# A change to a kernel

A Trainium2 kernel in raw Bass. Each change is traced through the code before it is run; then its result is given, and at the end why.

## The inputs

The reference program's inputs, by name, type and shape:

~~~text
x: float32 [1, 256, 256, 128]
L0_conv_mask: float32 [1, 256, 256]
L0_conv_ln_w: float32 [128]
L0_conv_ln_b: float32 [128]
L0_conv_w_tri: float32 [128, 4]
L0_conv_w_q: float32 [128, 128]
L0_conv_w_k: float32 [128, 128]
L0_conv_w_v: float32 [128, 128]
L0_conv_w_g: float32 [128, 128]
L0_conv_b_g: float32 [128]
L0_conv_w_o: float32 [128, 128]
L0_conv_b_o: float32 [128]
L1_conv_in_proj_w: float32 [512, 128]
L1_conv_conv_w: float32 [256, 1, 3, 3]
L1_conv_conv_b: float32 [256]
L1_conv_x_proj_w: float32 [4, 40, 256]
L1_conv_dt_projs_w: float32 [4, 256, 8]
L1_conv_dt_projs_b: float32 [4, 256]
L1_conv_A_logs: float32 [1024, 16]
L1_conv_Ds: float32 [1024]
L1_conv_ln_w: float32 [256]
L1_conv_ln_b: float32 [256]
L1_conv_out_proj_w: float32 [128, 256]
~~~

## The kernel

This version passes the check below. Parts that the changes do not touch are left out, as marked.

~~~python
from contextlib import ExitStack
import concourse.bass as bass
from concourse import mybir
P = 128
ALU = mybir.AluOpType
ACT = mybir.ActivationFunctionType
F32 = mybir.dt.float32
BF16 = mybir.dt.bfloat16
def wait(eng, sem, value):
    if not (isinstance(value, int) and value <= 0):
        eng.wait_ge(sem, value)
def turns(n, h, more=0):
    return (n - h) * 8 + 16 * more
def layer0(nc, T, N):
    HD, NH = 32, 4
    NT = N // P
# ... lines 17 to 20 left out
    with ExitStack() as ctx:
        def sb(name, shape, dt=F32):
            return ctx.enter_context(nc.sbuf_tensor(name, shape, dt))
# ... lines 24 to 34 left out
        with ExitStack() as c:
            CH, TOK = 2 * N // P, P
            xin = c.enter_context(nc.sbuf_tensor("xin", [P, 2, TOK, P], F32))
            st = c.enter_context(nc.sbuf_tensor("gst", [P, 32, CH, 6], F32))
            mvg = c.enter_context(nc.sbuf_tensor("mvg", [P, 32, 2], F32))
# ... lines 40 to 49 left out
            with nc.Block() as block:
                @block.sync
                def _(sp):
                    for k in range(CH):
                        wait(sp, s_red, k - 1)
# ... lines 55 to 61 left out
                def _(dve):
                    nc.vector.memset(mean_w[:], 1.0 / P)
                    nc.vector.memset(eps0[:], 1e-5)
                    for k in range(CH):
                        dve.wait_ge(s_x[k % 2], turns(k, k % 2, 1))
                        for gr in range(32):
                            last = nc.vector.bn_stats(st[:, gr, k], xin[:, k % 2, :, 4 * gr:4 * gr + 4])
                        last.then_inc(s_red, 1)
                    dve.wait_ge(s_red, CH)
                    for gr in range(32):
                        last = nc.vector.bn_aggr(mvg[:, gr], st[:, gr])
                    last.then_inc(s_v, 1)
# ... lines 74 to 78 left out
                    nc.vector.tensor_tensor(dev[:], dev[:], dev[:], ALU.mult).then_inc(s_v, 1)
# ... lines 80 to 95 left out
        with ExitStack() as c:
# ... lines 97 to 100 left out
            xh = c.enter_context(nc.sbuf_tensor("xh", [P, BUFS, W2, P], F32))
            bs = c.enter_context(nc.sbuf_tensor("bs", [P, BUFS, W2, 6], F32))
            mv0 = c.enter_context(nc.sbuf_tensor("mv0", [P, BUFS, W2, 2], F32))
            sd = c.enter_context(nc.sbuf_tensor("sd", [P, BUFS, W2], F32))
# ... lines 105 to 110 left out
            pt = c.enter_context(nc.psum_tensor("pt", [P, 2, 512], F32))
# ... lines 112 to 142 left out
            with nc.Block() as block:
                @block.sync
                def _(sp):
                    sp.dma_start(wtri[:], T["w_tri"], allow_slow_non_contiguous=True).then_inc(s_w, 16)
                    sp.dma_start(mk[:], T["mask"][0].rearrange("(a p) n -> p a n", p=P)).then_inc(s_w, 16)
                    def load(n, h):
                        wait(sp, s_gn, n * 2 - 7)
                        src = x_rows[bass.ds(2 * n, 2)] if not isinstance(n, int) else x_rows[2 * n:2 * n + 2]
                        sp.dma_start(xt[:, h], src.rearrange("r (a p) c -> p (r a) c", p=P)).then_inc(s_x[h], 16)
                    def store_xn(n, h):
                        sp.wait_ge(s_xo, n + 1)
                        sp.dma_start(xnT[n] if isinstance(n, int) else xnT[bass.ds(n, 1)].rearrange("o p t -> (o p) t"), xo[:, h]).then_inc(s_so[h], 16)
# ... lines 155 to 176 left out
                def _(pool):
                    def turn(n, h, stages):
# ... lines 179 to 181 left out
                        wait(pool, s_t, n - 3)
                        nc.gpsimd.tensor_tensor(xh[:, h], xt[:, h], gmx[:].unsqueeze(1).to_broadcast([P, W2, P]), ALU.subtract).then_inc(s_gn, 1)
                        pool.wait_ge(s_gn, n * 2 + 1)
                        nc.gpsimd.tensor_tensor(xh[:, h], xh[:, h], grx[:].unsqueeze(1).to_broadcast([P, W2, P]), ALU.mult).then_inc(s_gn, 1)
                    pairs(pool, turn)
                @block.vector
                def _(dve):
                    dve.wait_ge(s_w, 32)
                    nc.vector.tensor_scalar(mk[:], mk[:], 1.0, 1e9, ALU.subtract, ALU.mult).then_inc(s_m, 1)
# ... lines 191 to 200 left out
                    def turn(t, h, stages):
                        m = (h - 1) % BUFS
                        if "new" in stages:
                            dve.wait_ge(s_gn, t * 2 + 2)
                            for a in range(W2):
                                last = nc.vector.bn_stats(bs[:, h, a], xh[:, h, a])
                            last.then_inc(s_bn, 1)
# ... lines 208 to 210 left out
                        if "new" in stages:
                            dve.wait_ge(s_bn, t * 2 + 1)
                            nc.vector.memset(held0[:], 0.0)
                            for a in range(W2):
                                last = nc.vector.bn_aggr(mv0[:, h, a], bs[:, h, a])
                            last.then_inc(s_bn, 1)
                        if "mid" in stages:
                            dve.wait_ge(s_rc, t)
                            for a in range(W2):
                                last = nc.vector.tensor_scalar(xh[:, m, a], xh[:, m, a], mv0[:, m, a, 0:1], sd[:, m, a:a + 1],
                                                               ALU.subtract, ALU.mult)
                            last.then_inc(s_ln, 1)
                    pairs(dve, turn)
                @block.scalar
                def _(act):
                    def turn(t, h, stages):
# ... lines 227 to 229 left out
                        if "end" in stages:
                            n, e = t - 2, (h - 2) % BUFS
                            act.wait_ge(s_b, n + 1)
                            wait(act, s_st[e], dmas(n, e))
                            nc.scalar.copy(tr[:, e], pb[:, h % 2]).then_inc(s_tr, 1)
                        if "mid" in stages:
                            n, m = t - 1, (h - 1) % BUFS
                            act.wait_ge(s_t, n + 1)
                            wait(act, s_so[m], dmas(n, m))
# ... lines 239 to 241 left out
                def _(pe):
                    pe.wait_ge(s_w, 32)
                    def turn(t, h, stages):
                        if "end" in stages:
                            pe.wait_ge(s_xo, t - 1)
                            wait(pe, s_tr, t - 3)
                            pe.matmul(pb[:, h % 2], wtri[:], xo[:, (h - 2) % BUFS], start=True, stop=True).then_inc(s_b, 1)
                        if "mid" in stages:
                            m = (h - 1) % BUFS
                            pe.wait_ge(s_ln, t)
                            wait(pe, s_xo, t - 2)
                            for a in range(W2):
                                mm = pe.transpose(pt[:, m % 2, a * P:(a + 1) * P], xh[:, m, a], ident0[:])
                            mm.then_inc(s_t, 1)
                    pairs(pe, turn)
        with ExitStack() as c:
            def sc(name, shape, dt=F32):
                return c.enter_context(nc.sbuf_tensor(name, shape, dt))
            def sem(name):
                return c.enter_context(nc.semaphore(name))
# ... lines 262 to 287 left out
            banks = c.enter_context(nc.psum_tensor("banks", [P, 8, 512], F32))
# ... lines 289 to 321 left out
            with nc.Block() as block:
                @block.sync
                def _(sp):
# ... lines 325 to 329 left out
                    sp.dma_start(bg[:], T["b_g"].partition_broadcast(P)).then_inc(s_w, 16)
# ... lines 331 to 338 left out
                    def turn(r, h, stages):
                        if isinstance(r, int) and r == 0:
                            load_row(0, 0)
                        if "new" in stages and not (isinstance(r, int) and r == N - 1):
                            wait(sp, s_sc, r * NH)
# ... lines 344 to 353 left out
                def _(pe):
                    pe.wait_ge(s_w, 16 * 8)
                    pe.wait_ge(s_ini, 1)
                    def project(r, h):
                        pe.wait_ge(s_xn[h], turns(r, h, 1))
                        wait(pe, s_qe, r)
                        for k in range(2):
                            mm = pe.matmul(ps_qk[:, k * N:(k + 1) * N], wqk[:, k], xn[:, h], start=True, stop=True)
                        mm.then_inc(s_qk, 1)
                        wait(pe, s_ve, r * 2)
                        for a in range(NT):
                            mm = pe.matmul(ps_vg[:, a * 256:(a + 1) * 256], xn[:, h, a * P:(a + 1) * P],
                                           wvg[:].rearrange("p k c -> p (k c)"), start=True, stop=True)
                        mm.then_inc(s_vg, 1)
                    def turned(r, h):
                        for d in range(NH):
                            pe.wait_ge(s_ex, r * NH + (d + 1))
                            for k in range(NT):
                                for a in range(NT):
                                    mm = pe.transpose(banks[:, 2 + d, (k * NT + a) * P:(k * NT + a + 1) * P],
                                                      ss[:, h, d, a, k * P:(k + 1) * P], ident0[:])
                            mm.then_inc(s_tf, 1)
                    def sums(r, h, d):
                        if d == 0:
                            wait(pe, s_gs, r)
                            pe.wait_ge(s_ve, r * 2 + 1)
                        pe.wait_ge(s_ta if d % 2 else s_tv, r * 2 + (d // 2 + 1))
                        for k in range(NT):
                            mm = pe.matmul(ps_o[HD * d:HD * d + HD, 0:N], vv[:, h, k, HD * d:HD * d + HD], pT[:, d, k],
                                           start=(k == 0), stop=(k == NT - 1))
                        if d == NH - 1:
                            mm.then_inc(s_o, 1)
                    def scores(r, h, d):
# ... lines 387 to 389 left out
                        wait(pe, s_ta if d % 2 else s_tv, r * 2 + (d // 2 - 1))
                        for a in range(NT):
# ... lines 392 to 394 left out
                            mm = pe.matmul(dst, ones3[HD * d:HD * d + 3], mrow[HD * d:HD * d + 3, h], start=False, stop=True)
                        mm.then_inc(s_sc, 1)
                    def turn_factors(r):
                        pe.wait_ge(s_dn, r * 2 + 2)
                        wait(pe, s_xe, r - 1)
                        for a in range(NT):
                            mm = pe.transpose(ps_x[:, a * P:(a + 1) * P], den[:, a].rearrange("p h d -> p (h d)"), ident0[:])
                        mm.then_inc(s_gt, 1)
                    def output(r, h):
                        pe.wait_ge(s_gs, r + 1)
                        pe.wait_ge(s_xr[h], turns(r, h, 1))
                        pe.wait_ge(s_fc, min(r + 2, N) if isinstance(r, int) else r + 2)
                        wait(pe, s_xe, r)
                        for a in range(NT):
                            dst = ps_x[:, N + a * P:N + (a + 1) * P]
                            pe.matmul(dst, wo0[:], goT[:, h, a * P:(a + 1) * P], start=True, stop=False)
                            mm = pe.matmul(dst, xr[:, h, a], ident0[:], start=False, stop=True)
                        mm.then_inc(s_xf, 1)
# ... lines 413 to 432 left out
                def _(act):
                    def turn(r, h, stages):
                        if "new" in stages:
                            act.wait_ge(s_qk, r + 1)
                            wait(act, s_sc, r * NH - NH)
# ... lines 438 to 441 left out
                        if "mid" in stages:
                            for d in (1, 3):
                                act.wait_ge(s_tf, r * NH + (d + 1 - NH))
                                wait(act, s_o, r - 1)
                                nc.scalar.copy(pT[:, d].rearrange("p k n -> p (k n)"), banks[:, 2 + d]).then_inc(s_ta, 1)
                        for d in range(NH):
                            if "mid" in stages and d == 1:
                                act.wait_ge(s_gt, r)
                                wait(act, s_gs, r - 1)
                                nc.scalar.copy(fT[:], ps_x[:, 0:N]).then_inc(s_fc, 1)
                            if "new" in stages:
                                act.wait_ge(s_nm, r * NH + (d + 1))
                                for a in range(NT):
                                    last = nc.scalar.activation(ss[:, h, d, a], ss[:, h, d, a], ACT.Exp, bias=nmx[:, h, d, a:a + 1],
                                                                accum_out=se[:, h, a, d:d + 1])
                                last.then_inc(s_ex, 1)
                        if "end" in stages:
                            act.wait_ge(s_xf, r - 1)
                            wait(act, s_out[h], turns(r - 2, h))
                            wait(act, s_bn, r - 3)
# ... lines 462 to 466 left out
                def _(dve):
# ... lines 468 to 470 left out
                    def factors(r, h):
                        dve.wait_ge(s_ex, r * NH + NH)
                        dve.wait_ge(s_ge, r + 1)
                        wait(dve, s_gt, r)
                        nc.vector.scalar_tensor_tensor(out=den[:].rearrange("p a h d -> p (a h) d"),
                                                       in0=ge[:, h].rearrange("p a (h d) -> p (a h) d", h=NH), scalar=1.0,
                                                       in1=se[:, h].rearrange("p a h -> p (a h)").unsqueeze(2).to_broadcast([P, NT * NH, HD]),
                                                       op0=ALU.add, op1=ALU.mult).then_inc(s_dn, 1)
                        dve.wait_ge(s_dn, r * 2 + 1)
                        nc.vector.reciprocal(den[:], den[:]).then_inc(s_dn, 1)
                    def gated(r, h):
                        dve.wait_ge(s_o, r + 1)
                        dve.wait_ge(s_fc, r + 1)
                        wait(dve, s_xf, r - 1)
                        nc.vector.tensor_tensor(goT[:, h], ps_o[:, 0:N], fT[:], ALU.mult).then_inc(s_gs, 1)
                    def turn(r, h, stages):
                        if "new" in stages:
# ... lines 488 to 490 left out
                            nc.vector.tensor_tensor(ge[:, h], vg[:, :, 1], bg[:].unsqueeze(1).to_broadcast([P, NT, P]), ALU.add).then_inc(s_ve, 1)
                        if "mid" in stages:
                            for d in (0, 2):
                                dve.wait_ge(s_tf, r * NH + (d + 1 - NH))
                                wait(dve, s_o, r - 1)
                                nc.vector.tensor_copy(pT[:, d].rearrange("p k n -> p (k n)"), banks[:, 2 + d]).then_inc(s_tv, 1)
                            factors(r - 1, 1 - h)
                        if "new" in stages:
                            for d in range(NH):
                                dve.wait_ge(s_sc, r * NH + (d + 1))
                                nc.vector.memset(held1[:, NH * h + d:NH * h + d + 1], 0.0)
                                for a in range(NT):
                                    last = nc.vector.tensor_tensor_reduce(ss[:, h, d, a], banks[:, 2 + d, a * N:(a + 1) * N], tri[:, a, d],
                                                                          1.0, -3.0e38, ALU.add, ALU.max, mx[:, h, d, a:a + 1])
                                last.then_inc(s_sm, 1)
# ... lines 506 to 515 left out
                    def minus(r, h, d):
                        dve.wait_ge(s_sm, r * NH + (d + 1))
                        nc.vector.tensor_scalar(nmx[:, h, d], mx[:, h, d], -1.0, None, ALU.mult).then_inc(s_nm, 1)
# ... lines 519 to 526 left out
                    nc.vector.tensor_tensor(dv[:], dv[:], dv[:], ALU.mult).then_inc(s_f, 1)
# ... lines 528 to 532 left out
        with ExitStack() as c:
# ... lines 534 to 549 left out
            with nc.Block() as block:
                @block.sync
                def _(sp):
# ... lines 553 to 555 left out
                    def step(k, h):
                        wait(sp, s_n, k - 1)
# ... lines 558 to 569 left out
                def _(dve):
# ... lines 571 to 573 left out
                    def step(k, h):
                        dve.wait_ge(s_x[h], turns(k, h, 1))
                        wait(dve, s_o[h], turns(k, h))
                        nc.vector.tensor_scalar(xb[:, h, :, 1:N + 1], xa[:, h], gm[:], gs[:], ALU.subtract, ALU.mult).then_inc(s_n, 1)
                    chunks(dve, step)
def layer1(nc, T, H, W):
    NB_ROW = W // 32
    NB = (H // 16) * NB_ROW
    KS = (0, 2, 1, 3)
# ... lines 583 to 588 stand in the diff
        def sem(name):
            return ctx.enter_context(nc.semaphore(name))
        dA = ctx.enter_context(nc.psum_tensor("dA", [P, 2, 2, 512], F32))
        yps = ctx.enter_context(nc.psum_tensor("yps", [P, 4, 256], F32))
        cps = ctx.enter_context(nc.psum_tensor("cps", [P, 512], F32))
        misc = ctx.enter_context(nc.psum_tensor("misc", [P, 512], F32))
# ... lines 595 to 597 left out
        selc = sb("selc", [96, NST, P], BF16)
# ... lines 599 to 605 left out
        aneg = sb("aneg", [P, 4, 2, NST])
# ... lines 607 to 614 left out
        xc = sb("xc", [P, 2, 4, P])
        xcT = sb("xcT", [P, 4, 2 * P])
        xs = sb("xs", [P, 2, 2, 512])
        xdbl = sb("xdbl", [104, 2, 512])
        part = sb("part", [96, 2, 512], BF16)
# ... lines 620 to 634 stand in the diff
        rstd = sb("rstd", [P, 4])
        held = sb("held", [P, 1])
        g = sb("g", [P, 2, 512])
        x1 = sb("x1", [P, 2, 8, 32])
        x1w = sb("x1w", [P, 512])
        outt = sb("outt", [P, 4, P])
        bscr = nc.dram_tensor("l1_bscr", [2, NST, 512], F32, kind="Internal").ap()
        with ExitStack() as c2:
            def sb2(name, shape, dt=F32):
# ... lines 644 to 654 stand in the diff
            s_ld2 = c2.enter_context(nc.semaphore("s_ld2"))
            s_zero = c2.enter_context(nc.semaphore("s_zero1"))
            s_v = c2.enter_context(nc.semaphore("s_v1"))
            s_scaled = c2.enter_context(nc.semaphore("s_scaled"))
            s_tp = c2.enter_context(nc.semaphore("s_tp1"))
            s_cp = c2.enter_context(nc.semaphore("s_cp1"))
            s_a = c2.enter_context(nc.semaphore("s_a1"))
            with nc.Block() as block:
                @block.sync
                def _(sp):
                    loads = [
# ... lines 666 to 668 left out
                        (xpw, T["x_proj_w"].rearrange("k c d -> c k d")),
# ... lines 670 to 678 left out
                        (selF, T["selc"]),
# ... lines 680 to 687 left out
                    sp.wait_ge(s_ld2, 16 * 8)
                @block.vector
                def _(dve):
                    nc.vector.memset(dpw, 0.0).then_inc(s_zero, 1)
# ... lines 692 to 698 stand in the diff
                    for f in range(2):
                        for t in range(9):
                            last = nc.vector.tensor_scalar(tmpw[:, f * 9 + t], win[:, f], cw[:, f, t:t + 1], None, ALU.mult)
                    last.then_inc(s_scaled, 1)
                    nc.vector.tensor_copy(selc[:], selF)
# ... lines 704 to 708 left out
                    nc.vector.tensor_scalar(nident[:], ident[0:96, 0:96], -1.0, None, ALU.mult)
                    dve.wait_ge(s_v, 4)
                    for f in range(2):
                        nc.vector.tensor_scalar(dsd[:, f], ident[:], dsum[:, f:f + 1], None, ALU.mult)
                    dve.wait_ge(s_a, 1)
                    nc.vector.tensor_scalar(aneg[:], a4[:], -1.0, None, ALU.mult)
# ... lines 715 to 745 left out
                def _(pe):
# ... lines 747 to 750 left out
                    srcs = [tmpw[:, t] for t in range(18)] + [win[:, 2], win[:, 3]]
                    srcs += [xpw[:, k, f * P:(f + 1) * P] for k in range(4) for f in range(2)]
# ... lines 753 to 761 left out
        s_inp = sem("s_inp")
        s_scan = sem("s_scan")
        s_hc = sem("s_hc")
        s_cb = sem("s_cb")
# ... lines 766 to 772 stand in the diff
        s_mf = sem("s_mf")
        s_me = sem("s_me")
        s_xg = sem("s_xg")
        s_x1 = sem("s_x1")
# ... lines 777 to 787 left out
        JOBS = {}
        for q in range(4):
            kind = "pre" if q == 3 else "own"
            JOBS[XPROJ[q]] = (kind, "xproj", (q + 1) % 4)
            JOBS[XPROJ[q] + 1] = (kind, "split", (q + 1) % 4, 1)
            JOBS[XPROJ[q] + 2] = (kind, "split", (q + 1) % 4, 2)
            JOBS[DT0[q]] = (kind, "dt", (q + 1) % 4, 0)
            JOBS[DT1[q]] = (kind, "dt", (q + 1) % 4, 1)
        for q, u in enumerate((5, 6)):
            JOBS[u] = ("post", "unpermute", q)
        for q, u in enumerate((12, 13)):
            JOBS[u] = ("post", "turn_back", q)
        JOBS[OUT_AT] = ("post", "out", 0)
        for f, u in enumerate((21, 22)):
            JOBS[u] = ("own", "gate", f)
        TAPS = ((0, 2, 4, 6, 8, 9), (0, 1, 3, 5, 7, 8, 9))
        for f, u in enumerate((24, 29)):
            for t in range(len(TAPS[f]) - 1):
                JOBS[u + t] = ("pre", "conv", f, t)
        for q, u in enumerate((41, 42)):
# ... lines 808 to 814 stand in the diff
            return [JOBS[u] for u in sorted(JOBS) if JOBS[u][0] in kinds and fills(JOBS[u])]
        PRE = order(("pre",))
        FIRST, FULL = order(("pre", "own")), order(("pre", "own", "post"))
        LAST = order(("own", "post"))
        POST = order(("post",))
        class Phase:
            def __init__(self, kinds, jobs, b, before):
                self.kinds, self.jobs, self.b, self.before = kinds, jobs, b, before
            def misc(self, job):
                return self.before + self.jobs.index(job) + 1
            def has(self, job):
                return job is not None and job[0] in self.kinds
# ... lines 827 to 836 left out
        PRO = Phase(("pre",), PRE, -1, 0)
        pre_slots = [u for u in sorted(JOBS) if JOBS[u][0] == "pre"]
        post_slots = [u for u in sorted(JOBS) if JOBS[u][0] == "post"]
# ... lines 840 to 842 left out
        def row0(b):
            return b // NB_ROW * 8 if not isinstance(b, int) else (b // NB_ROW) * 8
        def col0(b):
            return b % NB_ROW * 32
        with nc.Block() as block:
            @block.sync
            def _(sp):
                def load_xg(b):
                    for s in range(2):
                        for q in range(2):
                            sp.dma_start(xg[:, s, 5 * q:5 * q + 5, :],
                                         xgp[:, bass.ds(row0(b) + (s * (H // 2) + 5 * q), 5), bass.ds(col0(b), 34)]).then_inc(s_xg, 16)
# ... lines 855 to 870 stand in the diff
                            dst = outd[0, bass.ds(row0(b) + s * (H // 2), 8), bass.ds(col0(b) + 8 * w, 8), :]
# ... lines 872 to 893 stand in the diff
                store(NB - 1)
                sp.wait_ge(s_ot, 16 * 8 * NB + 16)
            @block.tensor
            def _(pe):
                def job(ph, j, b):
# ... lines 899 to 901 left out
                    else:
                        n = ph.misc(j if fills(j) else ("pre", "conv", j[2], len(TAPS[j[2]]) - 2)) - 1
                        if not (isinstance(n, int) and n == 0):
                            pe.wait_ge(s_me, n)
                    if what == "conv":
# ... lines 907 to 909 left out
                        for t in range(TAPS[f][slot], TAPS[f][slot + 1]):
                            dy, dx = t // 3, t % 3
                            mm = pe.matmul(misc[:, :], wconv[:, f, t], xg[:, :, dy:dy + 8, dx:dx + 32],
                                           start=(t == 0), stop=(t == 8))
                        if t == 8:
                            mm.then_inc(s_mf, 1)
                    elif what == "to_pixels":
                        q = j[2]
                        pe.wait_ge(s_silu, b + 1)
                        for p in range(2):
                            for f in range(2):
                                mm = pe.transpose(misc[:, (2 * p + f) * P:(2 * p + f + 1) * P], xc[:, f, 2 * q + p], ident[:])
                        mm.then_inc(s_mf, 1)
                    elif what == "permute":
                        p = j[2]
                        for f in range(2):
                            mm = pe.matmul(misc[:, f * 256:f * 256 + 256], xcT[:, p, f * P:(f + 1) * P], pfwd[:], start=True, stop=True)
                        mm.then_inc(s_mf, 1)
                    elif what == "xproj":
                        step = j[2]
                        for f in range(2):
                            mm = pe.matmul(misc[0:104, :], wx[:, KS[step], f], xs[:, KS[step] % 2, f],
                                           start=(f == 0), stop=(f == 1))
                        mm.then_inc(s_mf, 1)
# ... lines 934 to 941 left out
                    elif what == "unpermute":
                        q = j[2]
                        pe.wait_ge(s_yout, b * 4 + 4)
                        for p in range(2):
                            for o in range(2):
                                mm = pe.matmul(misc[:, p * 256:p * 256 + 256], pbwd[:, o], yT[:, 2 * q + p, o * 256:o * 256 + 256],
                                               start=(o == 0), stop=(o == 1))
                        mm.then_inc(s_mf, 1)
                    elif what == "turn_back":
# ... lines 951 to 953 left out
                        for f in range(2):
                            for p in range(2):
                                mm = pe.transpose(misc[:, (2 * f + p) * P:(2 * f + p + 1) * P], yp[:, 2 * q + p, f * P:(f + 1) * P], ident[:])
                        mm.then_inc(s_mf, 1)
                    elif what == "out":
                        pe.wait_ge(s_g, b + 1)
                        pe.wait_ge(s_x1w, b + 1)
                        for p in range(4):
# ... lines 962 to 964 left out
                            mm = pe.matmul(dst, x1w[:, p * P:(p + 1) * P], ident[:], start=False, stop=True)
                        mm.then_inc(s_mf, 1)
                def spread_c(ph, u):
                    step = u // NST
                    if u % NST == 0:
                        pe.wait_ge(s_me, ph.misc(("own" if step else "pre", "split", step, 2)))
                    pe.matmul(cps[:, :], selc[:, u % NST], part[:, u // NST % 2], start=True, stop=True).then_inc(s_cb, 1)
                for u in pre_slots:
                    job(PRO, JOBS[u], 0)
                spread_c(PRO, 0)
                def body(ph):
                    b = ph.b
                    last = "pre" not in ph.kinds
                    for u in range(UN):
                        pe.wait_ge(s_hc, b * UN + (u + 1))
                        if u + 1 < UN:
                            spread_c(ph, u + 1)
                        elif not last:
                            spread_c(ph, 0)
                        first = u % 32 == 0
                        for p in range(4):
# ... lines 986 to 992 stand in the diff
                        if u in DS_AT:
                            p = DS_AT.index(u)
                            for f in range(2):
                                pe.matmul(yps[:, p, f * P:(f + 1) * P], xs[:, 0, f, p * P:(p + 1) * P], dsd[:, f],
                                          start=False, stop=False, skip_group_check=True)
                        j = JOBS.get(u)
                        if ph.has(j):
                            job(ph, j, {"pre": b + 1, "own": b, "post": b - 1}[j[0]])
                n = phases(pe, body)
                for u in post_slots:
                    job(Phase(("post",), POST, NB, n), JOBS[u], NB - 1)
            @block.scalar
            def _(act):
                def take(ph, j, b):
# ... lines 1007 to 1014 left out
                    elif what == "gate":
                        wait(act, s_g, b)
                        nc.scalar.copy(sz[:, j[2]].rearrange("p w (r x) -> p r w x", x=8),
                                       misc[:].rearrange("p (r w x) -> p r w x", w=4, x=8)).then_inc(s_me, 1)
                    elif what == "permute":
                        p = j[2]
                        wait(act, s_dtu, b * 4)
                        nc.scalar.copy(xs[:, :, :, p * P:(p + 1) * P].rearrange("p o f l -> p f o l"),
                                       misc[:].rearrange("p (f o l) -> p f o l", f=2, o=2)).then_inc(s_me, 1)
                    elif what == "xproj":
                        n = b * 4 + j[2]
                        wait(act, s_bst, n * 16 - 16)
                        nc.scalar.copy(xdbl[:, j[2] % 2], misc[0:104, :])
                        wait(act, s_cb, n * NST - NST)
                        nc.scalar.copy(part[:, j[2] % 2], misc[0:96, :]).then_inc(s_me, 1)
                    elif what == "split":
                        for r in range(32 * j[3], 96, 32):
                            last = nc.scalar.copy(part[r:r + 32, j[2] % 2], misc[r:r + 32, :])
                        last.then_inc(s_me, 1)
                    elif what == "dt":
# ... lines 1035 to 1037 left out
                        wait(act, s_dt, n)
                        if f == 0:
                            wait(act, s_dtu, n - 1)
# ... lines 1041 to 1052 left out
                def silus(ph, conv, gate):
                    nc.scalar.preload_act_table(ACT.Silu)
                    act.wait_ge(s_me, ph.misc(("pre", "conv", 1, len(TAPS[1]) - 2) if conv else ("own", "gate", 1)))
                    if gate:
                        last = nc.scalar.activation(sz[:], sz[:], ACT.Silu)
                    if conv:
                        last = nc.scalar.activation(xc[:], xc[:], ACT.Silu)
                    last.then_inc(s_silu, 1)
# ... lines 1061 to 1068 left out
                    nc.scalar.activation(rstd[:], mv[:, :, 1], ACT.Ln, bias=epsc[:]).then_inc(s_rs, 1)
                    act.wait_ge(s_rs, b * 2 + 1)
                    nc.scalar.activation(rstd[:], rstd[:], ACT.Exp, scale=-0.5).then_inc(s_rs, 1)
                def decay(v, b):
                    step, st = v // NST, v % NST
# ... lines 1074 to 1083 stand in the diff
                        last = nc.scalar.activation(out[:, f, :, lo:hi],
                                                    dtv[:, step % 2, f].rearrange("p (s l) -> p s l", l=P)[:, :, lo:hi],
                                                    ACT.Exp, scale=aneg[:, KS[step], f, st:st + 1])
                    last.then_inc(s_dec, 1)
                def residual(b):
# ... lines 1089 to 1091 left out
                def order_out(o, b):
                    act.wait_ge(s_y, b * UN + 32 * (o + 1))
                    for h in range(2):
                        nc.scalar.copy(yT[:, 2 * h:2 * h + 2, 256 * o:256 * o + 256],
                                       yps[:, 2 * h:2 * h + 2]).then_inc(s_yout, 1)
                nc.scalar.preload_act_table_set(TABLES)
                for u in pre_slots:
# ... lines 1099 to 1124 stand in the diff
                end = Phase(("post",), POST, NB, n)
                order_out(1, NB - 1)
                for u in post_slots:
                    take(end, JOBS[u], NB - 1)
                    if JOBS[u] == ("post", "unpermute", 1):
# ... lines 1130 to 1132 left out
            def _(dve):
# ... lines 1134 to 1139 left out
                        dve.wait_ge(s_ot, b * 128 + 16)
                        nc.vector.tensor_copy(outt[:], misc[:].rearrange("p (w c) -> p w c", w=4)).then_inc(s_me, 1)
                def scan(v, b):
                    step = v // NST
                    dve.wait_ge(s_dec, b * UN + (v + 1))
# ... lines 1145 to 1158 stand in the diff
                    n = b * 4 + step
                    dve.wait_ge(s_soft, n * 2 + 2)
                    nc.vector.tensor_tensor(dtv[:, step % 2], vab[:], dtv[:, step % 2], ALU.add).then_inc(s_dt, 1)
                def ln_stats(ph, b):
                    dve.wait_ge(s_me, ph.misc(("post", "unpermute", 1)))
                    for p in range(4):
                        last = nc.vector.bn_stats(bst[:, p], yp[:, p])
                    last.then_inc(s_stat, 1)
                    dve.wait_ge(s_stat, b * 2 + 1)
                    nc.vector.memset(held[:], 0.0)
                    for p in range(4):
                        last = nc.vector.bn_aggr(mv[:, p], bst[:, p])
                    last.then_inc(s_stat, 1)
                def ln_apply(b):
                    dve.wait_ge(s_rs, b * 2 + 2)
                    for p in range(4):
                        last = nc.vector.tensor_scalar(yp[:, p], yp[:, p], mv[:, p, 0:1], rstd[:, p:p + 1],
                                                       ALU.subtract, ALU.mult)
                    last.then_inc(s_ln, 1)
# ... lines 1178 to 1181 left out
                def body(ph):
                    b = ph.b
                    last = "pre" not in ph.kinds
                    for u in range(UN):
                        if u + 1 < UN:
                            scan(u + 1, b)
                        elif not last:
                            scan(0, b + 1)
                        times_c(u, b)
                        j = JOBS.get(u - 2 if u == OUT_AT + 2 else u - 1)
                        if ph.has(j) and u != OUT_AT + 1:
                            take(ph, j, {"pre": b + 1, "own": b, "post": b - 1}[j[0]])
                        for q in range(4):
                            if u == DT_AT[q] and not (q == 3 and last):
                                dt_of((q + 1) % 4, b + 1 if q == 3 else b)
                        if "post" in ph.kinds and u == LN_AT:
                            ln_stats(ph, b - 1)
                        if "post" in ph.kinds and u == LN_AT + 2:
                            ln_apply(b - 1)
                n = phases(dve, body)
                end = Phase(("post",), POST, NB, n)
                ln_stats(end, NB - 1)
                ln_apply(NB - 1)
# ... lines 1205 to 1220 stand in the diff
                def gated(ph, b):
                    pool.wait_ge(s_me, ph.misc(("post", "turn_back", 1)))
                    nc.gpsimd.tensor_tensor(g[:], g[:], sz[:].rearrange("p f w c -> p f (w c)"), ALU.mult).then_inc(s_g, 1)
                dtu_of(0, 0)
                for v in range(3):
                    inputs(v, 0)
                def body(ph):
                    b = ph.b
                    last = "pre" not in ph.kinds
                    for u in range(UN):
                        if u + 3 < UN:
                            inputs(u + 3, b)
                        elif not last:
                            inputs(u + 3 - UN, b + 1)
                        for q in range(4):
                            at = ((q + 1) % 4, b + 1 if q == 3 else b)
                            if q == 3 and last:
# ... lines 1238 to 1280 left out
def kernel(**inputs):
# ... lines 1282 to 1291 left out
    N = inputs["x"].shape[1]
# ... lines 1293 to 1295 left out
~~~

## The check

Each version is built for the chip and then run in the instruction-level simulator with its race detector on. The run must end, and the outputs must be finite and agree with the reference within bounds. A version can fail by a data race, a semaphore race, a deadlock, NaN or inf, wrong values, a read of memory that it has not written, or a refusal by the build. The simulator fills memory that was never written with NaN and refuses most reads of bytes that still belong to an earlier tile.

## Change 1, to the kernel above

~~~diff
--- before.py
+++ after.py
@@ -583,6 +583,7 @@
     TABLES = "natural_log_exp_and_others"
     NST = 16
     UN = 4 * NST
+    HB = 2
     with ExitStack() as ctx:
         def sb(name, shape, dt=F32):
             return ctx.enter_context(nc.sbuf_tensor(name, shape, dt))
@@ -620,15 +621,12 @@
         vab = sb("vab", [P, 2, 512])
         dtv = sb("dtv", [P, 2, 2, 512])
         dtu = sb("dtu", [P, 2, 2, 512])
-        bb = sb("bb", [P, 2, NST, 512])
+        bb = sb("bb", [P, 4, 4, 512])
         dbu = sb("dbu", [P, 4, 2, 512])
-        dA2 = sb("dA2", [P, 2, 2, 512])
         hst = sb("hst", [P, 4, 1024])
-        hc = sb("hc", [P, 2, 1024])
+        hc = sb("hc", [P, HB, 1024])
         sz = sb("sz", [P, 2, 4, P])
         yT = sb("yT", [P, 4, 512])
-        def dec(v):
-            return dA[:, v % 4] if v % 4 < 2 else dA2[:, v % 4 - 2]
         yp = xcT
         bst = sb("bst", [P, 4, 6])
         mv = sb("mv", [P, 4, 2])
@@ -644,11 +642,12 @@
                 return c2.enter_context(nc.sbuf_tensor(name, shape, dt))
             win = xs.rearrange("p a b c -> p (a b c)")[:, 0:512].rearrange("p (t c) -> p t c", t=4)
             cw = sb2("cw", [P, 2, 9])
-            tmpw = bb[:, 0].rearrange("p a b -> p (a b)")[:, 0:18 * P].rearrange("p (t c) -> p t c", c=P)
-            xpw = bb[0:40, 1].rearrange("p a b -> p (a b)")[:, 0:1024].rearrange("p (k d) -> p k d", k=4)
+            bbf = bb.rearrange("p q a b -> p (q a b)")
+            tmpw = bbf[:, 0:18 * P].rearrange("p (t c) -> p t c", c=P)
+            xpw = bbf[0:40, 18 * P:18 * P + 1024].rearrange("p (k d) -> p k d", k=4)
             dpw = dbu.rearrange("p a b c -> p (a b c)")[:, 0:8 * 104].rearrange("p (k f r) -> p k f r", k=4, f=2)
             opw = hst.rearrange("p a b -> p (a b)")[:, 0:256]
-            selF = bb[0:96, 1].rearrange("p a b -> p (a b)")[:, 1024:1024 + NST * P].rearrange("p (k d) -> p k d", k=NST)
+            selF = bbf[0:96, 18 * P + 1024:18 * P + 1024 + NST * P].rearrange("p (k d) -> p k d", k=NST)
             dsr = sb2("dsr", [P, 4, 2])
             a4 = sb2("a4", [P, 4, 2, NST])
             s_ld = c2.enter_context(nc.semaphore("s_ld1"))
@@ -692,7 +691,6 @@
                     nc.vector.memset(wx[:], 0.0).then_inc(s_v, 1)
                     nc.vector.memset(zeros[:], 0.0)
                     nc.vector.memset(dA[:], 0.0)
-                    nc.vector.memset(dA2[:], 0.0)
                     nc.vector.memset(epsc[:], 1e-5)
                     dve.wait_ge(s_ld, 16 * 14)
                     dve.wait_ge(s_v, 1)
@@ -766,7 +764,7 @@
         s_y = sem("s_y")
         s_yout = sem("s_yout")
         s_bst = sem("s_bst")
-        s_bld = sem("s_bld")
+        s_bld = [sem(f"s_bld{q}") for q in range(4)]
         s_soft = sem("s_soft")
         s_dt = sem("s_dt")
         s_dtu = sem("s_dtu")
@@ -808,7 +806,7 @@
             JOBS[u] = ("pre", "to_pixels", q)
         for p, u in enumerate((43, 44, 45, 46)):
             JOBS[u] = ("pre", "permute", p)
-        DS_AT, LN_AT, GATED_AT, SILU_AT = (7, 8, 9, 10), 8, 15, 35
+        DS_AT, LN_AT, GATED_AT, SILU_AT = (7, 8, 9, 10), 8, 15, 37
         def fills(job):
             return not (job[1] == "conv" and job[3] < len(TAPS[job[2]]) - 2)
         def order(kinds):
@@ -855,16 +853,16 @@
                 def load_x1(b):
                     for s in range(2):
                         sp.dma_start(x1[:, s], x1d[:, bass.ds(row0(b) + s * (H // 2), 8), bass.ds(col0(b), 32)]).then_inc(s_x1, 16)
-                def send_b(ph, step, b):
+                def write_b(ph, step, b):
                     n = b * 4 + step
                     sp.wait_ge(s_me, ph.misc(("own" if step else "pre", "xproj", step)))
-                    if not (isinstance(n, int) and n < 2):
-                        sp.wait_ge(s_bld, 16 * n - 16)
                     sp.dma_start(bscr[step % 2], xdbl[16:32, step % 2, :]).then_inc(s_bst, 16)
                     sp.wait_ge(s_bst, n * 16 + 16)
-                    if not (isinstance(n, int) and n < 2):
-                        sp.wait_ge(s_inp, n * 16 - 16)
-                    sp.dma_start(bb[:, step % 2], bscr[step % 2].partition_broadcast(P)).then_inc(s_bld, 16)
+                def load_b(q, b):
+                    step = q // 4
+                    if not (isinstance(b, int) and b * UN + 4 * q < 16):
+                        sp.wait_ge(s_inp, b * UN + (4 * q - 12))
+                    sp.dma_start(bb[:, q % 4], bscr[step % 2, 4 * (q % 4):4 * (q % 4) + 4].partition_broadcast(P)).then_inc(s_bld[q % 4], 16)
                 def store(b):
                     for s in range(2):
                         for w in range(4):
@@ -872,22 +870,33 @@
                             sp.dma_start(dst, outt[64 * s:64 * s + 64, w, :]).then_inc(s_ot, 16)
                 sp.sem_inc(s_ot, 16)
                 load_xg(0)
-                send_b(PRO, 0, 0)
+                write_b(PRO, 0, 0)
+                for q in range(4):
+                    load_b(q, 0)
                 def body(ph):
                     b = ph.b
                     if "post" in ph.kinds:
                         load_x1(b - 1)
-                    send_b(ph, 1, b)
-                    send_b(ph, 2, b)
+                    write_b(ph, 1, b)
+                    for q in range(4, 8):
+                        load_b(q, b)
+                    write_b(ph, 2, b)
+                    load_b(8, b)
                     if "pre" in ph.kinds:
                         sp.wait_ge(s_mf, ph.misc(("own", "gate", 1)))
                         load_xg(b + 1)
                     if "post" in ph.kinds:
                         sp.wait_ge(s_me, ph.misc(("post", "out", 0)))
                         store(b - 1)
-                    send_b(ph, 3, b)
+                    for q in range(9, 12):
+                        load_b(q, b)
+                    write_b(ph, 3, b)
+                    for q in range(12, 16):
+                        load_b(q, b)
                     if "pre" in ph.kinds:
-                        send_b(ph, 0, b + 1)
+                        write_b(ph, 0, b + 1)
+                        for q in range(4):
+                            load_b(q, b + 1)
                 phases(sp, body)
                 load_x1(NB - 1)
                 sp.wait_ge(s_me, len(PRE) + len(FIRST) + (NB - 2) * len(FULL) + len(LAST) + len(POST))
@@ -986,7 +995,7 @@
                             if first and p % 2 == 0 and (u or not (isinstance(b, int) and b == 0)):
                                 pe.wait_ge(s_yout, b * 4 + (2 if u else 0) - 1 + p // 2)
                             for f in range(2):
-                                mm = pe.matmul(yps[:, p, f * P:(f + 1) * P], hc[:, u % 2, f * 512 + p * P:f * 512 + (p + 1) * P],
+                                mm = pe.matmul(yps[:, p, f * P:(f + 1) * P], hc[:, u % HB, f * 512 + p * P:f * 512 + (p + 1) * P],
                                                ident[:], is_transpose=True, start=first and p % 2 == 0 and f == 0,
                                                stop=(u % 32 == 31), skip_group_check=True)
                         mm.then_inc(s_y, 1)
@@ -1074,10 +1083,10 @@
                     back = KS[step] >= 2
                     if st == 0:
                         act.wait_ge(s_dt, b * 4 + step + 1)
-                    wait(act, s_scan, b * UN + (v - 3))
-                    out = dec(v).rearrange("p f (s l) -> p f s l", l=P)
+                    wait(act, s_scan, b * UN + (v - 1))
+                    out = dA[:, v % 2].rearrange("p f (s l) -> p f s l", l=P)
                     lo, hi = (0, P - 1) if back else (1, P)
-                    if st < 4:
+                    if st < 2:
                         at = P - 1 if back else 0
                         nc.scalar.copy(out[:, :, :, at], zeros[:].rearrange("p (f s) -> p f s", f=2))
                     for f in range(2):
@@ -1099,26 +1108,26 @@
                     take(PRO, JOBS[u], 0)
                     if JOBS[u] == ("pre", "conv", 1, len(TAPS[1]) - 2):
                         silus(PRO, True, False)
-                for v in range(4):
+                for v in range(2):
                     decay(v, 0)
                 def body(ph):
                     b = ph.b
                     last = "pre" not in ph.kinds
                     for u in range(UN):
+                        if u + 2 < UN:
+                            decay(u + 2, b)
+                        elif not last:
+                            decay(u + 2 - UN, b + 1)
                         if u == 0 and "post" in ph.kinds:
                             order_out(1, b - 1)
                         if u == 32:
                             order_out(0, b)
-                        if u + 4 < UN:
-                            decay(u + 4, b)
-                        elif not last:
-                            decay(u + 4 - UN, b + 1)
-                        j = JOBS.get(u)
+                        j = JOBS.get(u - 2)
                         if ph.has(j):
                             take(ph, j, {"pre": b + 1, "own": b, "post": b - 1}[j[0]])
                         if u == SILU_AT:
                             silus(ph, not last, True)
-                        if u == LN_AT + 1 and "post" in ph.kinds:
+                        if u == LN_AT + 2 and "post" in ph.kinds:
                             rstd_of(b - 1)
                             residual(b - 1)
                 n = phases(act, body)
@@ -1145,14 +1154,14 @@
                     dve.wait_ge(s_inp, b * UN + (v + 1))
                     wait(dve, s_hc, b * UN + (v - 3))
                     way = slice(None, None, -1) if KS[step] >= 2 else slice(None)
-                    nc.vector.tensor_tensor_scan(hst[:, v % 4, way], dec(v).rearrange("p f c -> p (f c)")[:, way],
+                    nc.vector.tensor_tensor_scan(hst[:, v % 4, way], dA[:, v % 2].rearrange("p f c -> p (f c)")[:, way],
                                                  dbu[:, v % 4].rearrange("p f c -> p (f c)")[:, way],
                                                  0.0, ALU.mult, ALU.add).then_inc(s_scan, 1)
                 def times_c(v, b):
                     dve.wait_ge(s_scan, b * UN + (v + 1))
                     dve.wait_ge(s_cb, b * UN + (v + 1))
                     wait(dve, s_y, b * UN + (v - 1))
-                    nc.vector.tensor_tensor(hc[:, v % 2].rearrange("p (f c) -> p f c", f=2),
+                    nc.vector.tensor_tensor(hc[:, v % HB].rearrange("p (f c) -> p f c", f=2),
                                             hst[:, v % 4].rearrange("p (f c) -> p f c", f=2),
                                             cps[:].unsqueeze(1).to_broadcast([P, 2, 512]), ALU.mult).then_inc(s_hc, 1)
                 def dt_of(step, b):
@@ -1205,16 +1214,15 @@
                 take(end, ("post", "out", 0), NB - 1)
             @block.gpsimd
             def _(pool):
-                def pool_wait(sem, value):
-                    pool.wait_ge(sem, value)
                 def inputs(v, b):
                     step, st = v // NST, v % NST
                     if st == 0:
                         pool.wait_ge(s_dtu, b * 4 + step + 1)
-                        pool.wait_ge(s_bld, b * 64 + (16 * step + 16))
+                    if v % 4 == 0:
+                        pool.wait_ge(s_bld[v // 4 % 4], b * 64 + (16 * step + 16))
                     wait(pool, s_scan, b * UN + (v - 3))
                     nc.gpsimd.tensor_tensor(dbu[:, v % 4], dtu[:, step % 2],
-                                            bb[:, step % 2, st].unsqueeze(1).to_broadcast([P, 2, 512]), ALU.mult).then_inc(s_inp, 1)
+                                            bb[:, v // 4 % 4, v % 4].unsqueeze(1).to_broadcast([P, 2, 512]), ALU.mult).then_inc(s_inp, 1)
                 def dtu_of(step, b):
                     pool.wait_ge(s_dt, b * 4 + (step + 1))
                     nc.gpsimd.tensor_tensor(dtu[:, step % 2], dtv[:, step % 2], xs[:, KS[step] % 2], ALU.mult).then_inc(s_dtu, 1)
~~~

### Trace

1. Hunks in order.
- `HB = 2` is new.
- `bb` goes from [P,2,16,512] to [P,4,4,512]; `dA2` and `dec` go; `hc` becomes [P,HB,1024].
- The setup views `tmpw`, `xpw`, `selF` move onto flat `bbf`. The memset of `dA2` goes.
- `s_bld` becomes four semaphores. `SILU_AT` goes from 35 to 37.
- Sync: `send_b` splits into `write_b` and `load_b` by quarter, and the body is reordered.
- PE and DVE index `hc` by `HB`.
- ACT: `decay` uses `dA[:, v % 2]`, waits `v - 1`, and zeroes for `st < 2`. The body runs decay two ahead, takes `JOBS.get(u - 2)`, and runs `rstd_of` at `LN_AT + 2`.
- DVE scan reads `dA[:, v % 2]`. Pool waits on `s_bld[...]` every four inputs; `pool_wait` goes.

2. Space and views. `bb` falls from 64 KiB to 32 KiB per partition and `dA2` frees 8 KiB. PSUM stays at dA 4 banks, yps 2, cps 1, misc 1. `bbf` has 8192 columns: tmpw 0..2303, xpw 2304..3327, selF 3328..5375. The views are disjoint and in bounds. The writers (loads of `xpw` and `selF`, DVE for `tmpw`) keep those names. Every main-loop write of `bb` is in the later block.

3. Can decay overwrite a dA slot still being scanned? decay(v) reuses the slot of scan(v-2). The line `wait(act, s_scan, b * UN + (v - 1))` means scan(v-2) has finished. For v=2, b=0 it waits 1; for v=0 of block b it waits 64b-1, so scan 62 is done, and that is slot 0. UN is even, so parity carries over. Scan(v-1) may run beside decay(v), but `dA[:, 0]` is two whole banks and `dA[:, 1]` the other two. The Trainium skill's PSUM page makes different banks safe, so there is no collision.

4. Is the edge column right with two slots? Step starts 0, 16, 32, 48 are even, so st 0 and 1 visit slots 0 and 1. Each writes its edge column plus the other 127, which refreshes the slot on a direction change. For st≥2 the edge keeps its zero, since forward writes 1..127 and backward 0..126. The values hold.

5. bb slots. load_b(q) fills slot q%4, last read by inputs 4(q-4)..4(q-4)+3. It waits `s_inp` ≥ 64b+4q-12.
- q=4, b=0: 4, so inputs 0..3 are done.
- q=0, b=1: 52, so inputs 48..51 are done.
- q=15: 48, so inputs 44..47 are done.

The first four loads in b=0 skip the wait on fresh slots. The shape is [P,4,512] on both sides. Pool reads `bb[:, v // 4 % 4, v % 4]`: v=21 gives slot 1, row 1, loaded by q=5 from bscr rows 4..7 of `bscr[1]`, so row 5 = st 5. This agrees.

6. `s_bld` counts. Each slot is loaded once per step, so step k of block b needs 64b+16k+16, as `pool.wait_ge(s_bld[v // 4 % 4], ...)` asks. Could two loads in flight share one semaphore, which the DMA page warns against? The next load of a slot follows an `s_inp` value that pool reaches only after its wait on the previous load, so no partial count can mix.

7. `write_b` lost its `s_bld` wait. Is the old reading of `bscr[step % 2]` finished? Before write_b(2), sync issued loads 4..7, and load 7 waited `s_inp` ≥ 16. Those inputs waited for loads 0..3, the readers of `bscr[0]`. Before write_b(3), load 11 waited 32, which covers loads 4..7. Before write_b(0,b+1), load 15 waited 48. Before the next write_b(1), load_b(3,b+1) waited 64(b+1). Read-after-write is covered by `sp.wait_ge(s_bst, n * 16 + 16)`. The DRAM race closes through the input chain.

8. Can sync now hang? load_b(8) waits 20 inputs, none of which needs `load_xg`. load_b(9) stands behind `store`, which waits for the DVE take at OUT_AT+2. That DVE trip has issued scan(OUT_AT+3), and inputs 36 onward need load 9, so OUT_AT ≤ 32 is required. OUT_AT is left out. Slots 21, 22 and 24..34 are occupied, so a slot between 14 and 23 would fit, after turn_back at 13. write_b(3) needs xproj of step 3 before inputs 48, which the previous program needed as well for its whole-step load.

9. ACT order. Before, take(k) followed decay(k+4); now, at u=k+2, it again follows decay(k+4). What changed is the wait: decay(k+4) needs scan(k+2), issued by DVE at trip k+1. Any DVE wait on ACT's take of slot k must therefore come at trip k+1 or later.
- `ln_stats` at trip 8 needs slot 6: ACT trip 8 needs scan(8), already issued at DVE trip 7.
- `ln_apply` at trip 10 needs `rstd_of` at ACT trip 10: decay(12) needs scan(10), issued at DVE trip 9.
- `dt_of` at `DT_AT[q]` needs the take of `DT1[q]`; it needs DT_AT ≥ DT1+1. Those constants are left out.
- A DVE take of slot k at trip k+1 needs PE job k, hence ACT's take of k-1 after decay(k+3), which needs scan(k+1), issued at trip k.

10. PE waits. At u=15, spread_c(16) waits the split of step 1. The last permitted scan is 17, which lets ACT reach trip 17, with slot 14 the last it can take. `order_out(0)` at ACT u=32 needs PE u=31, where spread_c(32) wants the split of step 2, so that split must be at slot ≤29. Slots 24..34 are conv, so it stands at 23 or earlier if no key collides. At u=32 decay(34) needs scan(32), issued at DVE trip 31; PE's wait on `s_yout` at 32 does not hold that back.

11. Block seam. At u=0 decay(2,b) comes before `order_out(1,b-1)` and needs scan(0,b), which DVE issues at trip 63 before times_c(63). PE's trip 63 follows and gives `s_y`. There is no cycle. Are late jobs dropped, since ACT reaches only slot 61? The old decay(0,b+1) stood at u=60 and needed the dt jobs taken, so those lie at 59 or below. The xproj precedes them; the splits' slots rest on left-out `XPROJ`.

12. SiLU at u=37: conv's last slot 34 is taken by ACT at 36, or by DVE at 35, before the wait on `s_me`. PE needs `s_silu` first at slot 41. Pool `gated` at 15 needs slot 13, taken at ACT trip 15 after scan(15), which needs inputs(15), issued long before. `sz` is overwritten only after `wait(act, s_g, b)`.

13. `hc` keeps two slots with the `s_y` wait of v-1. No printed line still uses `pool_wait`, `dec`, `dA2` or `send_b`.

14. Weighing. No fault follows from the printed lines. The riskiest new access is `write_b` overwriting `bscr` without a direct wait on the loads; it is closed by `sp.wait_ge(s_inp, b * UN + (4 * q - 12))` in the loads ahead of it. What remains is a possible deadlock through unseen `DT_AT` against `DT1`, or through OUT_AT. The forecast is a pass.

Verdict before the run: it passes the check (chance of passing: 80 in 100).

### Result

The version passed the check.

## Why change 1 passed

A near version failed with a semaphore race:

~~~text
SemaphoreRace: Pool (I-9361) waits for semaphore $188 s_bld >= 16, which can be met by SP (I-3258) (incremented it to 16) and also by SP (I-3261) (incremented it to 64): on hardware the wait may pass after either.
~~~

From that version to this one:

~~~diff
--- before.py
+++ after.py
@@ -765,5 +765,5 @@
         s_yout = sem("s_yout")
         s_bst = sem("s_bst")
-        s_bld = sem("s_bld")
+        s_bld = [sem(f"s_bld{q}") for q in range(4)]
         s_soft = sem("s_soft")
         s_dt = sem("s_dt")
@@ -857,6 +857,4 @@
                     n = b * 4 + step
                     sp.wait_ge(s_me, ph.misc(("own" if step else "pre", "xproj", step)))
-                    if not (isinstance(n, int) and n < 2):
-                        sp.wait_ge(s_bld, 64 * n - 64)
                     sp.dma_start(bscr[step % 2], xdbl[16:32, step % 2, :]).then_inc(s_bst, 16)
                     sp.wait_ge(s_bst, n * 16 + 16)
@@ -865,5 +863,5 @@
                     if not (isinstance(b, int) and b * UN + 4 * q < 16):
                         sp.wait_ge(s_inp, b * UN + (4 * q - 12))
-                    sp.dma_start(bb[:, q % 4], bscr[step % 2, 4 * (q % 4):4 * (q % 4) + 4].partition_broadcast(P)).then_inc(s_bld, 16)
+                    sp.dma_start(bb[:, q % 4], bscr[step % 2, 4 * (q % 4):4 * (q % 4) + 4].partition_broadcast(P)).then_inc(s_bld[q % 4], 16)
                 def store(b):
                     for s in range(2):
@@ -1222,5 +1220,5 @@
                         pool.wait_ge(s_dtu, b * 4 + step + 1)
                     if v % 4 == 0:
-                        pool.wait_ge(s_bld, b * 256 + (4 * v + 16))
+                        pool.wait_ge(s_bld[v // 4 % 4], b * 64 + (16 * step + 16))
                     wait(pool, s_scan, b * UN + (v - 3))
                     nc.gpsimd.tensor_tensor(dbu[:, v % 4], dtu[:, step % 2],
~~~

The easiest place to break is the wait for quarters of `bb`. Sync issues `load_b(0, 0)` to `load_b(3, 0)` with no wait between them, so four loads can be in flight.

In the near version all four added 16 to one `s_bld`. Pool's first wait, `b * 256 + (4 * v + 16)`, is 16 at v=0. The message says I-3258 brings the count to 16 and I-3261 to 64, and that either can meet the wait. They are likely the first and fourth of these loads. The DMA page of the Trainium skill gives the rule: a DMA's 16 increments arrive separately, so early ones from later loads can fill the count before the first load has landed. It asks for one semaphore per in-flight slot.

The passing code has `s_bld[q % 4]`, and Pool waits on `s_bld[v // 4 % 4]` for `b * 64 + (16 * step + 16)`. A slot's next load waits for `s_inp >= b * UN + (4 * q - 12)`. Pool reaches that count only after its wait on the slot's previous load, so one semaphore never has two loads in flight.

The near version also held `sp.wait_ge(s_bld, 64 * n - 64)` before `bscr` is rewritten. Its removal is safe: before step 2, load 7 has waited for 16 inputs, and these waited for loads 0 to 3, the readers of `bscr[0]`.

On a chip. No chip run of this version is shown, and a pass in the simulator leaves that open.

The trace in hindsight. Step 6 decided it: it asked whether two loads could share a semaphore in flight and closed that through `s_inp`. Step 7 closed the dropped wait before the `bscr` rewrite; its counts 16, 32, 48 and 64(b+1) recount correctly. 

Steps 8 to 11 rested in part on left-out lines: the values of `OUT_AT`, `DT_AT`, `DT1` and `XPROJ`, and in step 10 whether a split job has work on PE. The pass settles these doubts for the simulated run: no deadlock arose there.

To carry over. When one load is split into several that are in flight together and the consumer waits for them one by one, check that each slot has its own completion semaphore, and that a slot's next load is issued only after a consumer that waited for the previous one.
